# A change to a kernel

A Trainium2 kernel in Tile for eight cores. Each change is traced through the code before it is run; then its result is given, and at the end why.

## The inputs

From the reference program:

~~~python
kernel_name = 'mk_xattn_ffn_d1_seqx_r4_f4103c'
~~~

The reference program's inputs, by name, type and shape, before any split over the cores:

~~~text
x: bfloat16 [4, 512, 512]
ctx_512: bfloat16 [4, 512, 128]
L0_xattn_W_k: bfloat16 [128, 128]
L0_xattn_b_k: bfloat16 [128]
L0_xattn_ln_gamma: bfloat16 [512]
L0_xattn_ln_beta: bfloat16 [512]
L0_ffn_Wg: bfloat16 [8, 512]
L0_ffn_W1: bfloat16 [8, 352, 512]
L0_ffn_W2: bfloat16 [8, 352, 512]
L0_ffn_W3: bfloat16 [8, 512, 352]
~~~

## The kernel

This version passes the check below.

~~~python
from contextlib import ExitStack
import concourse.bass as bass
from concourse import mybir
from concourse.libnrt import (
    TRN2_NUM_CORES_PER_NODE,
    CoreAddress,
    get_dma_mask_from_physical,
    logical_to_physical_core_id,
)
from concourse.masks import make_identity
BF = mybir.dt.bfloat16
F32 = mybir.dt.float32
ALU = mybir.AluOpType
ACTF = mybir.ActivationFunctionType
AX = mybir.AxisListType
C = 48
NJ = C // 16
HS = [(0, 128), (128, 128), (256, 96)]
GROUP = [list(range(8))]
def input_shard_spec():
    return {
        "x": (("core_a", "core_b"), "hbm", None),
        "ctx_512": (("core_a", "core_b"), None, None),
    }
def kernel(tc, ins, outs):
    nc = tc.nc
    x, ctx = ins["x"], ins["ctx_512"]
    wk, gam, bet = ins["L0_xattn_W_k"], ins["L0_xattn_ln_gamma"], ins["L0_xattn_ln_beta"]
    wg, w1, w2, w3 = (ins["L0_ffn_" + n] for n in ("Wg", "W1", "W2", "W3"))
    out = outs[0]
    with tc.sbuf_pool(name="sb", bufs=1) as sb, ExitStack() as stack, tc.sbuf_pool(name="wk", bufs=2) as wp, \
            tc.psum_pool(name="ps", bufs=2) as ps:
        ctxn = sb.tile([128, 4, 128], BF, name="ctxn")
        nc.sync.dma_start(out=ctxn[:], in_=ctx[0].rearrange("(p c) d -> p c d", c=4))
        xin = sb.tile([128, 2, 512], BF, name="xin")
        xv = x[0].rearrange("(t p) d -> p t d", p=128)
        nc.scalar.dma_start(out=xin[:, 0], in_=xv[:, 0])
        wkn = sb.tile([128, 128], BF, name="wkn")
        nc.sync.dma_start(out=wkn[:], in_=wk[:, :])
        nc.scalar.preload_act_table_set("exp_and_others")
        nc.sync.dma_start(out=xin[:, 1], in_=xv[:, 1])
        gb = sb.tile([128, 2, 512], BF, name="gb")
        nc.sync.dma_start(out=gb[:, 0], in_=gam[:].partition_broadcast(128))
        nc.sync.dma_start(out=gb[:, 1], in_=bet[:].partition_broadcast(128))
        wgn = sb.tile([8, 512], BF, name="wgn")
        nc.sync.dma_start(out=wgn[:], in_=wg[:, :])
        wr = [sb.tile([128, 3, 512], BF, name=f"wr{i}") for i in range(2)]
        w3r = sb.tile([128, 4, 352], BF, name="w3r")
        def load_expert(e, wr, w3r):
            one = bass.ds(e, 1)
            for i, w in enumerate((w1, w2)):
                nc.sync.dma_start(out=wr[i][:, 0:2], in_=w[one, 0:256].rearrange("e (i p) d -> p (e i) d", p=128))
                nc.sync.dma_start(out=wr[i][:96, 2], in_=w[one, 256:352].rearrange("e p d -> (e p) d"))
            nc.sync.dma_start(out=w3r[:], in_=w3[one].rearrange("e (k p) h -> p (e k) h", p=128))
        load_expert(nc.sync.partition_id(), wr, w3r)
        idb = sb.tile([128, 128], BF, name="idb")
        make_identity(nc, idb[:])
        mean = sb.tile([128, 128], BF, name="mean")
        nc.vector.memset(mean[:], 1.0 / 512)
        flag = sb.tile([1, 9], mybir.dt.int32, name="flag")
        wsrc = sb.tile([128, 512], BF, name="wsrc")
        nc.vector.memset(wsrc[:], 0.0)
        mhalf = sb.tile([128, 1], F32, name="mhalf")
        nc.gpsimd.memset(mhalf[:], -0.5)
        tri = sb.tile([128, 128], BF, name="tri")
        nc.gpsimd.memset(tri[:], 1.0)
        nc.gpsimd.affine_select(out=tri[:], in_=tri[:], compare_op=ALU.is_gt, fill=0.0, base=0,
                                pattern=[[1, 128]], channel_multiplier=-1)
        iota = sb.tile([128, C], BF, name="iota")
        nc.gpsimd.iota(iota[:], pattern=[[1, C]], base=1, channel_multiplier=0,
                       allow_small_or_imprecise_dtypes=True)
        def pst(shape, dt, tag):
            return ps.tile(shape, dt, tag=tag, name=tag)
        def copy(eng, dst, src):
            if eng is nc.scalar:
                eng.copy(dst, src)
            else:
                eng.tensor_copy(dst, src)
        cc = sb.tile([128, 4, 128], BF, name="cc")
        am = sb.tile([128, 128], BF, name="am")
        cT = sb.tile([128, 4, 128], BF, name="cT")
        bT = sb.tile([128, 4, 128], BF, name="bT")
        bTg = sb.tile([128, 4, 128], BF, name="bTg")
        wgh = sb.tile([128, 2, 4, 8], BF, name="wgh")
        xTs = [sb.tile([128, 4, 128], BF, name=f"xT{t}") for t in range(2)]
        def cp(row):
            return row.rearrange("q (p c) -> q c p", c=4)
        def warm(n, cols=256):
            w_ps = pst([128, 512], F32, "y")
            for _ in range(n):
                nc.tensor.matmul(w_ps[:, :cols], lhsT=mean[:], rhs=wsrc[:, :cols], start=True, stop=True)
        def x_t(t):
            xt_ps = pst([128, 4, 128], BF, "tp")
            for c in range(4):
                nc.tensor.transpose(xt_ps[:, c], xin[:, t, c::4], idb[:])
            nc.scalar.copy(xTs[t][:], xt_ps[:])
        def keys():
            cT_ps = pst([128, 4, 128], BF, "tp")
            for c in range(4):
                nc.tensor.transpose(cT_ps[:, c], ctxn[:, c], idb[:])
            mc_ps = pst([128, 1], F32, "y")
            for c in range(4):
                nc.tensor.matmul(mc_ps[:], lhsT=ctxn[:, c], rhs=mean[:, 0:1], start=(c == 0), stop=(c == 3))
            m_ps = pst([128, 128], F32, "y")
            for c in range(4):
                nc.tensor.matmul(m_ps[:], lhsT=mean[:], rhs=ctxn[:, c], start=(c == 0), stop=(c == 3))
            mc = sb.tile([128, 1], F32, name="mc")
            nc.vector.tensor_copy(mc[:], mc_ps[:])
            nc.vector.tensor_scalar(cT[:], cT_ps[:], mc[:], None, ALU.subtract)
            nc.vector.tensor_tensor(cc[:], ctxn[:], m_ps[:].unsqueeze(1).broadcast_to([128, 4, 128]), ALU.subtract)
            T0.bn()
            a_ps = pst([128, 128], F32, "y")
            nc.tensor.matmul(a_ps[:], lhsT=wkn[:], rhs=wkn[:], start=True, stop=True)
            nc.scalar.copy(am[:], a_ps[:])
            x_t(0)
            b_ps = pst([128, 512], F32, "b")
            nc.tensor.matmul(b_ps[:], lhsT=am[:], rhs=cT[:].rearrange("d c p -> d (c p)"), start=True, stop=True)
            router_t()
            bv = b_ps[:].rearrange("d (c p) -> d c p", c=4)
            nc.scalar.copy(bT[:], bv)
            nc.vector.tensor_mul(bTg[:], bv, cp(gb[:, 0]))
        wgr = sb.tile([128, 4, 8], BF, name="wgr")
        def router_t():
            wg_ps = pst([128, 4, 8], BF, "tp")
            for c in range(4):
                nc.tensor.transpose(wg_ps[:, c], wgn[:, c::4], idb[:8, :8])
            nc.vector.tensor_copy(wgr[:], wg_ps[:])
        def router_w():
            wm_ps = pst([128, 8], F32, "y")
            for c in range(4):
                nc.tensor.matmul(wm_ps[:], lhsT=mean[:], rhs=wgr[:, c], start=(c == 0), stop=(c == 3))
            wgc = sb.tile([128, 4, 8], F32, name="wgc")
            nc.vector.tensor_tensor(wgc[:], wgr[:], wm_ps[:].unsqueeze(1).broadcast_to([128, 4, 8]), ALU.subtract)
            nc.vector.tensor_copy(wgh[:, 0], wgc[:])
            nc.vector.tensor_tensor(wgh[:, 1], wgc[:], wgh[:, 0], ALU.subtract)
        xr = [sb.tile([128, 8, 4, C], BF, name=f"xr{t}") for t in range(2)]
        yr = [sb.tile([128, NJ, 512], BF, name=f"yr{t}") for t in range(2)]
        oall = [sb.tile([128, 8, 512], BF, name=f"oall{t}") for t in range(2)]
        for t in range(2):
            nc.gpsimd.memset(oall[t][:].bitcast(F32), 0.0)
        cl = stack.enter_context(tc.collective(
            replica_groups=GROUP, sems=6, shared_outs=[b[:] for b in (*xr, *yr, *oall)]))
        def rsqrt(out, var, eps):
            nc.gpsimd.tensor_scalar(out[:], var[:], eps, None, ALU.add)
            nc.gpsimd.tensor_tensor(out[:], out[:], mhalf[:], ALU.pow)
        class Tok:
            def __init__(self, t):
                self.t = t
                self.xT, self.xi = xTs[t], xin[:, t]
            def new(self, name, shape, dt=F32):
                setattr(self, name, sb.tile(shape, dt, name=f"{name}_{self.t}"))
                return getattr(self, name)
            def bn(self):
                st, mv = self.new("st", [128, 6]), self.new("mv", [128, 2])
                nc.vector.bn_stats(st[:], self.xi)
                nc.vector.bn_aggr(mv[:], st[:])
                nc.vector.tensor_scalar(self.new("eb", [128, 1])[:], mv[:, 1:2], 512e-6, 512e-6 * 1e-5,
                                        ALU.mult, ALU.add)
                nc.vector.tensor_scalar(self.new("nm2", [128, 1])[:], mv[:, 0:1], -1.0, -1.0 / 512,
                                        ALU.mult, ALU.add)
            def u(self):
                u_ps = pst([128, 128], F32, "y")
                for c in range(4):
                    nc.tensor.matmul(u_ps[:], lhsT=cc[:, c], rhs=self.xT[:, c], start=(c == 0), stop=(c == 3))
                nc.scalar.copy(self.new("us", [128, 128], BF)[:], u_ps[:])
            def s(self):
                self.s_ps, self.g_ps = pst([128, 512], F32, "a"), pst([128, 512], F32, "b")
                for dst, m in ((self.s_ps, bT), (self.g_ps, bTg)):
                    nc.tensor.matmul(dst[:], lhsT=self.us[:], rhs=m[:].rearrange("d c p -> d (c p)"),
                                     start=True, stop=True)
            def sx(self):
                sx_ps = pst([128, 8], F32, "y")
                for i in range(2):
                    for c in range(4):
                        nc.tensor.matmul(sx_ps[:], lhsT=self.xT[:, c], rhs=wgh[:, i, c],
                                         start=(i + c == 0), stop=(i + c == 4))
                nc.vector.tensor_copy(self.new("sxs", [128, 8])[:], sx_ps[:])
            def sq(self):
                junk, ssq = self.new("junk", [128, 512], BF), self.new("ssq", [128, 1])
                nc.scalar.activation(junk[:], self.s_ps[:], ACTF.Square, scale=512 ** -0.5, accum_out=ssq[:])
                rsqrt(self.new("rs", [128, 1]), ssq, self.eb[:])
            def center(self):
                nc.gpsimd.tensor_scalar(self.new("xc", [128, 512])[:], self.xi, self.nm2[:], None, ALU.add)
            def z(self):
                nc.vector.scalar_tensor_tensor(self.new("zs", [128, 4, 128])[:],
                                               self.g_ps[:].rearrange("t (c p) -> t c p", c=4), self.rs[:],
                                               cp(gb[:, 1]), ALU.mult, ALU.add)
            def mx(self):
                nc.vector.tensor_reduce(self.new("nmx", [128, 1])[:], self.zs[:].rearrange("t c p -> t (c p)"),
                                        AX.X, ALU.max, negate=True)
            def ex(self):
                nc.scalar.activation(self.new("es", [128, 4, 128], BF)[:], self.zs[:], ACTF.Exp, bias=self.nmx[:],
                                     accum_out=self.new("den", [128, 1])[:])
            def et(self):
                self.et_ps = pst([128, 4, 128], BF, "tp")
                for c in range(4):
                    nc.tensor.transpose(self.et_ps[:, c], self.es[:, c], idb[:])
            def x1(self):
                ri = self.new("ri", [128, 1])
                nc.vector.reciprocal(ri[:], self.den[:])
                x1 = self.new("xs1", [128, 512])
                nc.vector.scalar_tensor_tensor(cp(x1[:]), self.es[:], ri[:], cp(self.xc[:]), ALU.mult, ALU.add)
            def se(self, eng):
                eT = self.new("eT", [128, 4, 128], BF)
                copy(eng, eT[:], self.et_ps[:])
                self.se_ps = pst([128, 8], F32, "y")
                for c in range(4):
                    nc.tensor.matmul(self.se_ps[:], lhsT=eT[:, c], rhs=wgh[:, 0, c], start=(c == 0), stop=(c == 3))
            def sq2(self):
                ssq = self.new("ssq2", [128, 1])
                nc.scalar.activation(self.junk[:], self.xs1[:], ACTF.Square, scale=512 ** -0.5, accum_out=ssq[:])
                rsqrt(self.new("r2", [128, 1]), ssq, 1e-5)
            def xn(self):
                xn = self.new("xns", [128, 512], BF)
                for k in (slice(0, 256), slice(256, 512)):
                    nc.scalar.mul(xn[:, k], self.xs1[:, k], self.r2[:])
            def sc(self):
                sc, m8, sel = self.new("scs", [128, 8]), self.new("m8", [128, 8]), self.new("sel", [128, 8], BF)
                nc.vector.scalar_tensor_tensor(sc[:], self.se_ps[:], self.ri[:], self.sxs[:], ALU.mult, ALU.add)
                nc.vector.max(m8[:], sc[:])
                nc.vector.tensor_scalar(sel[:], sc[:], m8[:, 1:2], None, ALU.is_ge)
                self.rk_ps = pst([128, 8], F32, "y")
                nc.tensor.matmul(self.rk_ps[:], lhsT=tri[:], rhs=sel[:], start=True, stop=True)
            def scm(self):
                nc.vector.tensor_scalar(self.new("scd", [128, 8])[:], self.scs[:], self.m8[:, 0:1], None, ALU.subtract)
            def p(self, eng):
                rp = self.new("rp", [128, 8])
                nc.vector.scalar_tensor_tensor(rp[:], self.rk_ps[:], 1.0, self.sel[:], ALU.add, ALU.mult)
                eng.tensor_tensor(self.new("P", [128, 8, C], BF)[:],
                                  iota[:].unsqueeze(1).broadcast_to([128, 8, C]),
                                  rp[:].unsqueeze(2).broadcast_to([128, 8, C]), ALU.is_equal)
            def ee(self):
                nc.scalar.activation(self.new("ees", [128, 8])[:], self.scd[:], ACTF.Exp, scale=self.r2[:])
            def d(self, ks, tags):
                xs = self.xs if ks[0] else self.new("xs", [128, 8, 4, C], BF)
                for k, tag in zip(ks, tags):
                    d_ps = pst([128, 8, C], F32, tag)
                    nc.tensor.matmul(d_ps[:], lhsT=self.xns[:, k * 128:(k + 1) * 128], rhs=self.P[:],
                                     start=True, stop=True)
                    copy(nc.vector if k % 2 else nc.scalar, xs[:, :, k], d_ps[:])
                if ks[-1] < 3:
                    return
                recv, dst = cl.sems[self.t], xr[self.t]
                n = cl.remote_dma_broadcast_einops(dst[:], xs[:], remote_sem=recv, rearrange="R p S k c -> S p R k c")
                cl.wait_inc(recv, n, acquire=[dst[:]])
            def gate(self):
                wu, wsm, w = self.new("wu", [128, 8]), self.new("wsm", [128, 1]), self.new("w", [128, 8])
                nc.vector.scalar_tensor_tensor(wu[:], self.ees[:], 1.0, self.sel[:], ALU.mult, ALU.mult,
                                               accum_out=wsm[:])
                nc.vector.reciprocal(wsm[:], wsm[:])
                nc.vector.tensor_scalar(w[:], wu[:], wsm[:], 0.5, ALU.mult, ALU.mult)
            def pwm(self, eng):
                eng.tensor_tensor(self.new("pw", [128, NJ, 8, 16], BF)[:],
                                  self.P[:].rearrange("p e (j c) -> p j e c", j=NJ),
                                  self.w[:].unsqueeze(1).unsqueeze(3).broadcast_to([128, NJ, 8, 16]), ALU.mult)
            def gate_t(self, eng):
                pt_ps = pst([128, NJ, 128], BF, "tp")
                for j in range(NJ):
                    nc.tensor.transpose(pt_ps[:, j], self.pw[:, j].rearrange("p e c -> p (e c)"), idb[:])
                copy(eng, self.new("pwT", [128, NJ, 128], BF)[:], pt_ps[:])
        wT = [sb.tile([128, 4, 352], BF, name=f"wT{i}") for i in range(2)]
        w3T = sb.tile([128, 3, 512], BF, name="w3T")
        def w12(i, m, eng, wr=wr, wT=wT):
            h0, hs = HS[i]
            t_ps = pst([128, 4, 128], BF, "tp")
            for k in range(4):
                nc.tensor.transpose(t_ps[:, k, :hs], wr[m][:hs, i, k * 128:(k + 1) * 128], idb[:hs, :hs])
            copy(eng, wT[m][:, :, h0:h0 + hs], t_ps[:, :, :hs])
        def w3t(i, eng, w3r=w3r, w3T=w3T):
            h0, hs = HS[i]
            t_ps = pst([128, 4, 128], BF, "tp")
            for k in range(4):
                nc.tensor.transpose(t_ps[:hs, k], w3r[:, k, h0:h0 + hs], idb[:])
            copy(eng, w3T[:hs, i], t_ps[:hs].rearrange("p a b -> p (a b)"))
        def glu(out, a, b, tmp):
            nc.scalar.activation(tmp[:, 0], a, ACTF.Tanh, scale=0.5)
            nc.vector.scalar_tensor_tensor(tmp[:, 1], tmp[:, 0], 1.0, a, ALU.add, ALU.mult)
            nc.vector.tensor_mul(out, tmp[:, 1], b)
        def steps(f, n):
            for _ in range(n):
                next(f, None)
        def count():
            c_ps = pst([1, 16], F32, "y")
            for t in range(2):
                nc.tensor.matmul(c_ps[:, t * 8:(t + 1) * 8], lhsT=mean[:, 0:1], rhs=T[t].sel[:], start=True, stop=True)
            over = sb.tile([1, 16], F32, name="over")
            nc.vector.tensor_scalar(over[:], c_ps[:], C / 512, None, ALU.is_gt)
            nc.vector.tensor_tensor(flag[:, 1:9], over[:, 0:8], over[:, 8:16], ALU.max)
            nc.vector.tensor_reduce(flag[:, 0:1], over[:], AX.X, ALU.max)
        def overflow():
            with tc.If(any_over > 0):
                xT2 = sb.tile([128, 4, 2, 128], BF, name="xT2")
                wo = [sb.tile([128, 8], F32, name=f"wo{t}") for t in range(2)]
                for t in range(2):
                    nc.vector.scalar_tensor_tensor(wo[t][:], T[t].rp[:], C + 0.5, T[t].w[:], ALU.is_gt, ALU.mult)
                    x_ps = pst([128, 4, 128], BF, "tp")
                    for k in range(4):
                        nc.tensor.transpose(x_ps[:, k], T[t].xns[:, k * 128:(k + 1) * 128], idb[:])
                    nc.vector.tensor_copy(xT2[:, :, t], x_ps[:])
                wr2 = [sb.tile([128, 3, 512], BF, name=f"wr2{i}") for i in range(2)]
                w3r2 = sb.tile([128, 4, 352], BF, name="w3r2")
                wT2 = [sb.tile([128, 4, 352], BF, name=f"wT2{i}") for i in range(2)]
                w3T2 = sb.tile([128, 3, 512], BF, name="w3T2")
                hT2 = sb.tile([128, 3, 256], BF, name="hT2")
                sg2 = sb.tile([128, 2, 256], F32, name="sg2")
                with tc.For_i(0, 8, 1) as e:
                    with tc.If(nc.values_load(flag[0:1, bass.ds(e + 1, 1)], min_val=0, max_val=1) > 0):
                        load_expert(e, wr2, w3r2)
                        for i in range(3):
                            w12(i, 0, nc.scalar, wr2, wT2)
                            w12(i, 1, nc.vector, wr2, wT2)
                            w3t(i, nc.vector, w3r2, w3T2)
                        for i, (h0, hs) in enumerate(HS):
                            ab = pst([128, 512], F32, "a"), pst([128, 512], F32, "b")
                            for dst, m in zip(ab, wT2):
                                for k in range(4):
                                    nc.tensor.matmul(dst[:hs, :256], lhsT=m[:, k, h0:h0 + hs],
                                                     rhs=xT2[:, k].rearrange("p t c -> p (t c)"),
                                                     start=(k == 0), stop=(k == 3))
                            glu(hT2[:hs, i], ab[0][:hs, :256], ab[1][:hs, :256], sg2[:hs])
                        for t in range(2):
                            y_ps = pst([128, 512], F32, "y")
                            for i, (h0, hs) in enumerate(HS):
                                nc.tensor.matmul(y_ps[:], lhsT=hT2[:hs, i, t * 128:(t + 1) * 128], rhs=w3T2[:hs, i],
                                                 start=(i == 0), stop=(i == 2))
                            nc.vector.scalar_tensor_tensor(T[t].xs1[:], y_ps[:], wo[t][:, bass.ds(e, 1)], T[t].xs1[:],
                                                           ALU.mult, ALU.add)
        def ffn(t):
            hT = wp.tile([128, 3, 8 * C], BF, name="hT")
            xv = xr[t][:].rearrange("p r k (j c) -> p k j r c", j=NJ)
            for i, (h0, hs) in enumerate(HS):
                a_ps = pst([128, 8 * C], F32, "a")
                b_ps = pst([128, 8 * C], F32, "b")
                for dst, m in ((a_ps, 0), (b_ps, 1)):
                    yield
                    for k in range(4):
                        nc.tensor.matmul(dst[:hs], lhsT=wT[m][:, k, h0:h0 + hs], rhs=xv[:, k],
                                         start=(k == 0), stop=(k == 3))
                glu(hT[:hs, i], a_ps[:hs], b_ps[:hs], wp.tile([128, 2, 8 * C], F32, name="sg")[:hs])
            yield
            ys = wp.tile([128, NJ, 512], BF, name="ys")
            for j in range(NJ):
                y_ps = pst([128, 512], F32, "y")
                for i, (h0, hs) in enumerate(HS):
                    nc.tensor.matmul(y_ps[:], lhsT=hT[:hs, i, j * 128:(j + 1) * 128], rhs=w3T[:hs, i],
                                     start=(i == 0), stop=(i == 2))
                if j % 2:
                    nc.vector.tensor_copy(ys[:, j], y_ps[:])
                else:
                    nc.scalar.copy(ys[:, j], y_ps[:])
            recv = cl.sems[2 + t]
            n = cl.remote_dma_broadcast_einops(
                yr[t][:].rearrange_multi_partition("(r c) j d -> r c j d", c=16),
                ys[:].rearrange_multi_partition("(s c) j d -> s c j d", c=16), remote_sem=recv,
                rearrange="R S c j d -> S R c j d")
            cl.wait_inc(recv, n, acquire=[yr[t][:]])
        def gather(dst, src, recv):
            for arm in tc.SwitchCoreId([mybir.EngineType.Pool], n=TRN2_NUM_CORES_PER_NODE):
                chip = arm.logical - arm.logical % 8
                addr = [CoreAddress.from_physical(logical_to_physical_core_id(chip + r, arm.node_id_4))
                        for r in range(8)]
                phys = [logical_to_physical_core_id(chip + r, arm.node_id_4) for r in range(8)]
                me = arm.logical % 8
                cl.remote_dma(dst[:, me], src[:], remote_sem=recv, pid=addr[0].pnc, routing_id=addr[0].rid,
                              dma_engine_mask=get_dma_mask_from_physical(phys[me], phys[0]))
                if me == 0:
                    n = sum(bin(get_dma_mask_from_physical(p, phys[0])).count("1") for p in phys)
                    cl.wait_inc(recv, n, acquire=[dst[:]])
        def combine(t):
            f_ps = pst([128, 512], F32, "y")
            for j in range(NJ):
                nc.tensor.matmul(f_ps[:], lhsT=T[t].pwT[:, j], rhs=yr[t][:, j], start=(j == 0), stop=(j == NJ - 1))
            fo = wp.tile([128, 512], BF, name="fo")
            nc.vector.scalar_tensor_tensor(fo[:], f_ps[:], T[t].nm2[:], T[t].xs1[:], ALU.subtract, ALU.add)
            gather(oall[t], fo, cl.sems[4 + t])
            ov = out.rearrange("b (h t p) d -> t p (b h) d", h=2, t=2)[t]
            nc.sync.dma_start(out=ov[:, 0:4], in_=oall[t][:, 0:4])
            nc.sync.dma_start(out=ov[:, 4:8], in_=oall[t][:, 4:8])
        V, A = nc.vector, nc.scalar
        T0, T1 = T = [Tok(0), Tok(1)]
        F0, F1 = ffn(0), ffn(1)
        stack.enter_context(tc.manual_schedule(
            engines={mybir.EngineType.PE, mybir.EngineType.Activation, mybir.EngineType.DVE}))
        G = nc.gpsimd
        warm(8)
        keys()
        T0.u()
        x_t(1)
        router_w()
        T0.s()
        T0.sq()
        T1.u()
        T1.bn()
        T0.center()
        T0.z()
        w12(0, 0, A)
        w12(0, 1, A)
        T1.s()
        T0.mx()
        T0.sx()
        T1.sx()
        warm(5)
        T0.ex()
        T1.sq()
        T1.center()
        T0.et()
        warm(5)
        T0.x1()
        T0.se(V)
        warm(4)
        T0.sq2()
        T0.sc()
        warm(5)
        T0.xn()
        T0.p(V)
        T1.z()
        T0.d((0, 1, 2, 3), "abab")
        T1.mx()
        T0.scm()
        T0.ee()
        T1.ex()
        w12(1, 0, A)
        w12(1, 1, V)
        warm(8)
        T1.et()
        T1.x1()
        w12(2, 0, A)
        steps(F0, 2)
        T1.se(V)
        T1.sq2()
        w12(2, 1, V)
        steps(F0, 1)
        T1.sc()
        T1.xn()
        T1.p(V)
        steps(F0, 2)
        T1.scm()
        T1.ee()
        w3t(0, A)
        T1.d((0, 1), "yy")
        w3t(1, A)
        w3t(2, V)
        steps(F0, 1)
        T1.d((2, 3), "yy")
        count()
        steps(F0, 1)
        T0.gate()
        T1.gate()
        T0.pwm(G)
        T1.pwm(G)
        any_over = nc.values_load(flag[0:1, 0:1], min_val=0, max_val=1)
        steps(F0, 1)
        overflow()
        steps(F1, 4)
        T0.gate_t(V)
        T1.gate_t(V)
        combine(0)
        steps(F1, 4)
        combine(1)
~~~

## The check

Each version is built for the chip and then run in the instruction-level simulator with its race detector on. The run must end, and the outputs must be finite and agree with the reference within bounds. A version can fail by a data race, a semaphore race, a deadlock, NaN or inf, wrong values, a read of memory that it has not written, or a refusal by the build. The simulator fills memory that was never written with NaN and refuses most reads of bytes that still belong to an earlier tile. Tile gives a tile its slot at its first write; tiles of one tag take their slots in the order in which the code first writes them, while other ready work may be reordered; a deadlock over slots is found when the kernel is built. The race detector takes semaphore waits and drains, with what follows from them, as order. Queue order serves between TensorE's matmuls and transposes, except in the row-tile case below; on another engine it does not order a compute instruction's write after an earlier compute instruction's read, whatever the distance. It also counts as data races, when nothing orders them, two engines on one PSUM bank and 32-partition quadrant, reads included; two matmuls from different row tiles of one tiling mode into one bank and quadrant; and two Pool instructions in which different Q7 cores both read or both write the same 16 partitions, the cores being counted from each operand's start partition. A wait on an engine's compute instruction covers its earlier compute instructions. Most reads of SBUF or PSUM bytes last written under another tensor's name are refused, padding included.

## Change 1, to the kernel above

~~~diff
--- before.py
+++ after.py
@@ -37,7 +37,7 @@
         nc.scalar.dma_start(out=xin[:, 0], in_=xv[:, 0])
         wkn = sb.tile([128, 128], BF, name="wkn")
         nc.sync.dma_start(out=wkn[:], in_=wk[:, :])
-        nc.scalar.preload_act_table_set("exp_and_others")
+        nc.scalar.preload_act_table_set("natural_log_exp_and_others")
         nc.sync.dma_start(out=xin[:, 1], in_=xv[:, 1])
         gb = sb.tile([128, 2, 512], BF, name="gb")
         nc.sync.dma_start(out=gb[:, 0], in_=gam[:].partition_broadcast(128))
@@ -140,7 +140,13 @@
             nc.gpsimd.memset(oall[t][:].bitcast(F32), 0.0)
         cl = stack.enter_context(tc.collective(
             replica_groups=GROUP, sems=6, shared_outs=[b[:] for b in (*xr, *yr, *oall)]))
-        def rsqrt(out, var, eps):
+        eps2 = sb.tile([128, 1], F32, name="eps2")
+        nc.vector.memset(eps2[:], 1e-5)
+        def rsqrt(out, var, eps, eng):
+            if eng is nc.scalar:
+                nc.scalar.activation(out[:], var[:], ACTF.Ln, bias=eps)
+                nc.scalar.activation(out[:], out[:], ACTF.Exp, scale=-0.5)
+                return
             nc.gpsimd.tensor_scalar(out[:], var[:], eps, None, ALU.add)
             nc.gpsimd.tensor_tensor(out[:], out[:], mhalf[:], ALU.pow)
         class Tok:
@@ -178,7 +184,7 @@
             def sq(self):
                 junk, ssq = self.new("junk", [128, 512], BF), self.new("ssq", [128, 1])
                 nc.scalar.activation(junk[:], self.s_ps[:], ACTF.Square, scale=512 ** -0.5, accum_out=ssq[:])
-                rsqrt(self.new("rs", [128, 1]), ssq, self.eb[:])
+                rsqrt(self.new("rs", [128, 1]), ssq, self.eb[:], nc.scalar)
             def center(self):
                 nc.gpsimd.tensor_scalar(self.new("xc", [128, 512])[:], self.xi, self.nm2[:], None, ALU.add)
             def z(self):
@@ -206,10 +212,10 @@
                 self.se_ps = pst([128, 8], F32, "y")
                 for c in range(4):
                     nc.tensor.matmul(self.se_ps[:], lhsT=eT[:, c], rhs=wgh[:, 0, c], start=(c == 0), stop=(c == 3))
-            def sq2(self):
+            def sq2(self, eng):
                 ssq = self.new("ssq2", [128, 1])
                 nc.scalar.activation(self.junk[:], self.xs1[:], ACTF.Square, scale=512 ** -0.5, accum_out=ssq[:])
-                rsqrt(self.new("r2", [128, 1]), ssq, 1e-5)
+                rsqrt(self.new("r2", [128, 1]), ssq, eps2[:], eng)
             def xn(self):
                 xn = self.new("xns", [128, 512], BF)
                 for k in (slice(0, 256), slice(256, 512)):
@@ -231,13 +237,13 @@
                                   rp[:].unsqueeze(2).broadcast_to([128, 8, C]), ALU.is_equal)
             def ee(self):
                 nc.scalar.activation(self.new("ees", [128, 8])[:], self.scd[:], ACTF.Exp, scale=self.r2[:])
-            def d(self, ks, tags):
+            def d(self, ks, tags, engs):
                 xs = self.xs if ks[0] else self.new("xs", [128, 8, 4, C], BF)
-                for k, tag in zip(ks, tags):
+                for k, tag, eng in zip(ks, tags, engs):
                     d_ps = pst([128, 8, C], F32, tag)
                     nc.tensor.matmul(d_ps[:], lhsT=self.xns[:, k * 128:(k + 1) * 128], rhs=self.P[:],
                                      start=True, stop=True)
-                    copy(nc.vector if k % 2 else nc.scalar, xs[:, :, k], d_ps[:])
+                    copy(eng, xs[:, :, k], d_ps[:])
                 if ks[-1] < 3:
                     return
                 recv, dst = cl.sems[self.t], xr[self.t]
@@ -329,14 +335,15 @@
             hT = wp.tile([128, 3, 8 * C], BF, name="hT")
             xv = xr[t][:].rearrange("p r k (j c) -> p k j r c", j=NJ)
             for i, (h0, hs) in enumerate(HS):
-                a_ps = pst([128, 8 * C], F32, "a")
-                b_ps = pst([128, 8 * C], F32, "b")
+                a_ps, b_ps = (pst([128, 8 * C], F32, n) for n in "ab")
+                tmp = wp.tile([128, 2, 8 * C], F32, name="sg")
                 for dst, m in ((a_ps, 0), (b_ps, 1)):
                     yield
                     for k in range(4):
                         nc.tensor.matmul(dst[:hs], lhsT=wT[m][:, k, h0:h0 + hs], rhs=xv[:, k],
                                          start=(k == 0), stop=(k == 3))
-                glu(hT[:hs, i], a_ps[:hs], b_ps[:hs], wp.tile([128, 2, 8 * C], F32, name="sg")[:hs])
+                yield
+                glu(hT[:hs, i], a_ps[:hs], b_ps[:hs], tmp[:hs])
             yield
             ys = wp.tile([128, NJ, 512], BF, name="ys")
             for j in range(NJ):
@@ -408,13 +415,14 @@
         T0.x1()
         T0.se(V)
         warm(4)
-        T0.sq2()
+        T0.sq2(A)
         T0.sc()
         warm(5)
         T0.xn()
+        nc.scalar.preload_act_table_set("exp_and_others")
         T0.p(V)
         T1.z()
-        T0.d((0, 1, 2, 3), "abab")
+        T0.d((0, 1, 2, 3), "abab", (A, V, A, V))
         T1.mx()
         T0.scm()
         T0.ee()
@@ -427,33 +435,35 @@
         w12(2, 0, A)
         steps(F0, 2)
         T1.se(V)
-        T1.sq2()
+        T1.sq2(G)
+        steps(F0, 1)
+        T1.sc()
+        steps(F0, 2)
+        T1.xn()
+        T1.p(V)
         w12(2, 1, V)
         steps(F0, 1)
-        T1.sc()
-        T1.xn()
-        T1.p(V)
+        T1.d((0, 1), "yy", (A, A))
         steps(F0, 2)
         T1.scm()
         T1.ee()
+        T1.d((2, 3), "yy", (A, V))
         w3t(0, A)
-        T1.d((0, 1), "yy")
         w3t(1, A)
         w3t(2, V)
-        steps(F0, 1)
-        T1.d((2, 3), "yy")
+        steps(F0, 2)
+        T0.gate()
+        T0.pwm(G)
+        T1.gate()
+        T1.pwm(G)
         count()
-        steps(F0, 1)
-        T0.gate()
-        T1.gate()
-        T0.pwm(G)
-        T1.pwm(G)
         any_over = nc.values_load(flag[0:1, 0:1], min_val=0, max_val=1)
         steps(F0, 1)
         overflow()
-        steps(F1, 4)
+        steps(F1, 6)
         T0.gate_t(V)
         T1.gate_t(V)
+        steps(F1, 1)
         combine(0)
         steps(F1, 4)
         combine(1)
~~~

### Trace

1. Hunks in order.
- The first table preload names `natural_log_exp_and_others`.
- `eps2` [128,1] F32 is added and memset on Vector. `rsqrt` gains `eng`, with a Scalar arm of Ln then Exp.
- `sq` passes `nc.scalar`; `sq2(eng)` passes `eps2[:]`.
- `d` takes an engine per k.
- `ffn` makes `tmp` (tag `sg`) early and gains a yield before `glu`.
- The schedule gains a second preload (`exp_and_others`) after `T0.xn()`.
- `T1.sc/xn/p/d`, `w12(2,1)`, `w3t`, the gates and `count` are interleaved anew, and step counts change.

2. Generator length. One trip of i now has yields before m=0, before m=1 and before `glu`, so next 1 stops before m0; 2 issues m0; 3 issues m1; 4 does glu i0; 5, 6, 7 are m0, m1, glu of i1; 8, 9, 10 are those of i2; 11 does `ys` and the send. F0 steps in the schedule: 2+1+2+1+2+2+1 = 11. F1: 6+1+4 = 11. Neither generator is left unfinished. `combine(0)` follows the end of F0 and `combine(1)` follows the end of F1.

3. Are the weights written before each matmul? Next 2 and 3 read columns 0:128 of `wT`, from `w12(0,*)`. Next 5 and 6 read 128:256, from `w12(1,*)`, issued before `steps(F0, 2)`. Next 8 reads `wT[0]` 256:352, from `w12(2,0,A)`; next 9 reads `wT[1]` 256:352, from `w12(2,1,V)`, now issued just before next 6. Next 11 reads `w3T`; all three `w3t` calls stand before next 9. Each read has an earlier writer.

4. Does the extra yield hold an `a` or `b` slot across a request that needs it? PSUM has tags tp, y, a, b, two banks each, 8 in all. `T0.d` uses a,b,a,b and copies all four out. F0 i0 writes a at next 2 and b at next 3, and releases both in next 4, before next 5 writes the second a. While i0 waits for glu, only `T1.sc` runs, with tag y. While i1 waits (after next 6), `T1.d((0,1), "yy")` runs, also y. i2's a is held over `T1.d((2,3), "yy")` and the tp tiles of `w3t`. In F1, after six steps, `gate_t` takes tp only, then step 7 is the glu. No a or b request lands in between.

5. Tag y. `T1.se` writes `se_ps`; `T1.sc` reads it and writes `rk_ps`; `T1.p` reads `rk_ps` before `T1.d` writes two y tiles, each copied out at once. The second pair, then `c_ps`, then `y_ps` follow with their readers immediately behind. No y tile waits on a reader placed after the third request.

6. Tag tp. The order is `w12(1,0)`, `w12(1,1)`, `T1.et_ps`, `w12(2,0)`, `w12(2,1)`, `w3t` three times. `w12(2,1)` needs a slot freed by `et_ps` or by the tile of `w12(2,0)`; the reader of `et_ps` is the copy in `T1.se(V)`, and both readers stand earlier in the code. The three manually scheduled engines therefore follow a code order that respects data and slot dependencies; no cycle forms.

7. `tmp` is requested early, but its first write is the Tanh in `glu`. Tag `sg` has 2 slots and its first writes keep the order i0, i1, i2, F1 i0 and so on. `tmp[:hs]` is written in plane 0 and read, then plane 1; for i=2 only 96 partitions are written and read. Nothing unwritten is touched.

8. The Scalar `rsqrt`: Ln(1·ssq + eb), then Exp(-0.5·ln), which gives (ssq+eb)^-0.5. The bias is `self.eb[:]`, [128,1] F32 in SBUF, a legal pointer operand. `T0.bn()` is in `keys`, before `T0.sq`; `T1.bn()` is before `T1.sq`. `eb` is at least 512e-6·1e-5 = 5.1e-9, positive, so Ln is finite. The Exp in place reads what Ln wrote; Tile makes that semaphore, as it tracks both accesses of `out`. A possible loss: the Trainium skill (ScalarE: Activation LUTs) gives exp about 165 ULP, near 2e-5 relative, which bf16 stages swamp. The route choice takes `rs` only through the softmax addition, so only a near tie could flip.

9. `eps2`: memset on Vector before the manual schedule, under its own name. Readers are the bias of `T0.sq2(A)` and the scalar of `gpsimd.tensor_scalar` for T1, the operand form `eb` had there. `mhalf` still serves that arm.

10. Table sets. Ln is used in T0.sq, T1.sq and T0.sq2, all before the second preload; Tanh is used only after it, inside glu from next 4. The Trainium skill says one set holds exp and ln, and that `exp_and_others` holds exp and tanh. Square and copy have to be in the first set or be reloaded; the skill calls cheap functions filler in every set and says the back end puts loads where needed. How the builder treats a second preload is not printed.

11. `d`: `ks[0]` is 0 for (0,1), so `xs` is created; for (2,3) `self.xs` is reused and the send occurs since `ks[-1]` is 3. Engines zip with k: A,V,A,V, then A,A and A,V. All four planes are written before the broadcast. `P` and `xns` of T1 exist, since `T1.xn` and `T1.p` precede it. `r2` for `T1.xn` comes from Pool after `T1.sq2(G)`.

12. Cross-core progress. The first F0 matmul waits for `xr[0]`, filled by each core's `T0.d`, issued before any F0 step. `T1.d` precedes any F1 step. `cl.sems` indices 0 to 5 keep their users and counts, one wait each.

13. Gates and count. `T0.gate` reads `ees` from `T0.ee`; `T1.gate` reads `ees` from `T1.ee`, issued before `T1.d((2,3))`. `pwm(G)` reads `P` and `w`, all operands from partition 0, so each Q7 core keeps its own partitions. `count` reads both `sel` tiles and writes `flag` before `values_load`. At `overflow`, F0 is finished and F1 not started, so no PSUM tile of a generator is open over the If.

14. Weighing. The step counts close at 11 and 11, slots are released before reuse, and the new operands are legal and written. The riskiest new access is the Ln with `bias=eps`, closed by `nc.vector.memset(eps2[:], 1e-5)` and by `bn` preceding `sq`. What remains is the unseen handling of the second preload and a small numeric shift. The forecast is that the version will pass.

Verdict before the run: it passes the check (chance of passing: 87 in 100).

### Result

The version passed the check.

## Why change 1 passed

A near version read memory that it had not written, or went out of bounds:

~~~text
concourse.bass_interp.WorkerFailure: Worker process crashed during simulation: 1 (exit code 1), 2 (exit code 1), 3 (exit code 1), 5 (exit code 1), 6 (exit code 1), 7 (exit code 1), 8 (exit code 1)
Worker 1 raised RuntimeError: Attempt to read data for sbuf tensor yr0_154 (id: 32) accessed memory that's uninitialized
(The other workers' errors are in this exception's `raised`, and on stderr.)
~~~

From that version to this one:

~~~diff
--- before.py
+++ after.py
@@ -439,15 +439,15 @@
         steps(F0, 1)
         T1.sc()
-        w12(2, 1, V)
-        steps(F0, 1)
+        steps(F0, 2)
         T1.xn()
         T1.p(V)
+        w12(2, 1, V)
         steps(F0, 1)
         T1.d((0, 1), "yy", (A, A))
         steps(F0, 2)
-        w3t(0, A)
         T1.scm()
         T1.ee()
         T1.d((2, 3), "yy", (A, V))
+        w3t(0, A)
         w3t(1, A)
         w3t(2, V)
@@ -461,9 +461,9 @@
         steps(F0, 1)
         overflow()
-        steps(F1, 5)
+        steps(F1, 6)
         T0.gate_t(V)
         T1.gate_t(V)
-        steps(F1, 2)
+        steps(F1, 1)
         combine(0)
-        steps(F1, 9)
+        steps(F1, 4)
         combine(1)
~~~

The place most easily broken is the number of resumptions. The added `yield` before `glu` takes `ffn` from 8 `next` calls to 11: three for each of three trips give nine, one more reaches the `yield` before `ys`, and the last makes the output and sends it. Only that eleventh call runs the matmuls into `y_ps`, `remote_dma_broadcast_einops` into `yr[t]` and `cl.wait_inc(recv, n, acquire=[yr[t][:]])`.

This version spends 2+1+2+1+2+2+1 = 11 on F0 before `combine(0)`, and 6+1+4 = 11 on F1 before `combine(1)`. The near version has `steps(F0, 1)` after `T1.sc()` where this one has `steps(F0, 2)`, so it makes 10. F0 then stops at the `yield` after the last `glu`, and neither send nor wait for `yr[0]` exists. `combine(0)` still reads `rhs=yr[t][:, j]`, which fits the message naming `yr0_154` as uninitialized.

F1 got 5+2+9 = 16 there, and the surplus is harmless, because `next(f, None)` swallows an exhausted generator. The near version's shortfall in F0 raised nothing at build time either; a generator left suspended at a `yield` is simply never resumed. The deciding rule comes from the code: a generator's tail is emitted only if enough calls reach it. The message confirms the result.

The trace in hindsight. The forecast was right. Step 2 decided it, by numbering the eleven calls and summing both generators to 11; steps 3 and 4 then tied the same numbers to the weights and to the `a` and `b` slots. The pass settles step 10's doubt about the second preload as far as the simulator goes, and step 8's doubt about a near tie for the inputs tested. Both had rested on the builder's unprinted handling and on an estimate. Table behaviour on a chip was not run.

To carry over. When a yield is added to a generator that emits instructions, recount the calls needed to reach its last statement and sum the schedule's calls before the first reader of its output, since `next(f, None)` reports neither a shortfall nor a surplus.
